# A change to a kernel

A Trainium2 kernel in raw Bass. Each change is traced through the code before it is run; then its result is given, and at the end why.

## The inputs

From the reference program:

~~~python
kernel_name = 'mk_recurrent_d2_jaxref_r4_14fd29'
~~~

The reference program's inputs, by name, type and shape:

~~~text
L0_attn_x: float32 [2, 2048, 256]
L0_attn_Wq: float32 [256, 256]
L0_attn_bq: float32 [256]
L0_attn_Wk: float32 [256, 256]
L0_attn_bk: float32 [256]
L0_attn_Wv: float32 [256, 256]
L0_attn_bv: float32 [256]
L0_attn_Wo: float32 [256, 256]
L0_attn_bo: float32 [256]
L0_attn_layerscale: float32 [256]
L0_ffn_router_weight: float32 [16, 256]
L0_ffn_e_bias: float32 [16]
L0_ffn_gate_w: float32 [16, 128, 256]
L0_ffn_up_w: float32 [16, 128, 256]
L0_ffn_down_w: float32 [16, 256, 128]
L0_ffn_sh_gate_w: float32 [256, 256]
L0_ffn_sh_up_w: float32 [256, 256]
L0_ffn_sh_down_w: float32 [256, 256]
L1_attn_k: float32 [2048, 256]
L1_attn_v: float32 [2048, 256]
L1_ffn_W1: float32 [1024, 256]
L1_ffn_b1: float32 [1024]
L1_ffn_W2: float32 [256, 1024]
L1_ffn_b2: float32 [256]
~~~

## The kernel

This version passes the check below. Parts that the changes do not touch are left out, as marked.

~~~python
from contextlib import ExitStack
import math
import concourse.bass as bass
from concourse import mybir
P = 128
D = 256
KC = D // P
B, S = 2, 2048
T = B * S
TT = T // P
G4 = 4
NCH = TT // G4
CW = G4 * P
E = 16
# ... lines 15 to 17 left out
NE = E + 2
# ... lines 19 to 22 left out
NB = 2048
FF = 1024
EPS = 1e-5
F32 = mybir.dt.float32
F16 = mybir.dt.float16
# ... lines 28 to 31 left out
X_S = 64.0
# ... lines 33 to 38 left out
K_S = 1024.0
GRAM_S = 64.0
QS_S = 16.0
GE_S = 64.0
QK_PS = X_S * WQK_S
VP_PS = X_S * WP_S
def build(nc, a, out):
    with ExitStack() as ctx:
        def sb(name, shape, dt=F32):
            return ctx.enter_context(nc.sbuf_tensor(name, shape, dt))
        def sem(name):
            return ctx.enter_context(nc.semaphore(name))
        def dram(name, shape, dt=F32):
# ... lines 52 to 65 left out
        x_c, s0_c, xn_c, moe_c, x1_c, f_c = (chunks(v) for v in (x_rows, s0_d, xn_d, moe_d, x1_d, f_d))
# ... lines 67 to 70 left out
        reg_x = sb("reg_x", [P, 8192])
        reg_qk = sb("reg_qk", [P, 8192])
        reg_v = sb("reg_v", [P, 4096])
        reg_e = sb("reg_e", [P, NE * 512 + NE * D])
# ... lines 75 to 77 left out
        xT = [f16(reg_x, h * 4096, 4096).rearrange("p (k t) -> p k t", k=KC) for h in range(2)]
        qkT = [f16(reg_qk, h * 4096, 4096).rearrange("p (k t) -> p k t", k=2 * KC) for h in range(2)]
        qsT = [f16(reg_qk, h * 4096, 4096).rearrange("p (k t) -> p k t", k=KC) for h in range(2)]
        vp = [f16(reg_v, h * 2048, 2048).rearrange("p (t e) -> p t e", e=D) for h in range(2)]
        vb = vp
        GU_W, DN_W = NE * 512, NE * D
        gu_all = reg_e[:, 0:GU_W].bitcast(F16).rearrange("p (e h k c) -> p e h k c", h=2, k=KC, c=D)
# ... lines 85 to 93 stand in the diff
        w1T = sb("w1T", [P, KC, FF], F16)
        w2T = sb("w2T", [P, FF // P, D], F16)
# ... lines 96 to 106 left out
        b2_b = sb("b2_b", [P, D])
# ... lines 108 to 121 left out
        xr = sb("xr", [P, 4, D])
        xin = sb("xin", [P, 2, G4, D])
        qk_rows4 = xin[:, :, :, :].rearrange("p a m d -> p (a m d)").bitcast(F16).rearrange(
            "p (r h c) -> p r h c", r=4, h=2)
        stat = sb("stat", [P, 2, G4, 6])
        mv = sb("mv", [P, 2, G4, 2])
        ve = sb("ve", [P, 2, G4])
        rstd = sb("rstd", [P, 2, G4])
        nmr = sb("nmr", [P, 2, G4])
        nn2 = sb("nn2", [P, 2, G4])
        rn2 = sb("rn2", [P, 2, G4])
# ... lines 133 to 135 left out
        xn = reg_w[:, 0:2048].rearrange("p (b m d) -> p b m d", b=2, d=D)
# ... lines 137 to 150 left out
        YR = 4
# ... lines 152 to 154 left out
        sgc = reg_e[:, 4096:4608].rearrange("p (r d) -> p r d", d=D)
# ... lines 156 to 164 stand in the diff
        scores, erank = w1_f[:, 0:512], w1_f[:, 512:1024]
# ... lines 166 to 181 left out
        bank = [ctx.enter_context(nc.psum_tensor(f"bank{i}", [P, 512], F32)) for i in range(8)]
        s_bank, a_bank = bank[:4], bank[4:]
# ... lines 184 to 204 left out
        def spread(ap, axis, n):
            shape = list(ap.shape)
            shape[axis] = n
            return ap.broadcast_to(shape)
# ... lines 209 to 211 left out
        def first_step(c):
            return isinstance(c, int) and c == 0
        def by(eng, n, m, body, head=0, pauses={}):
# ... lines 215 to 229 left out
        def at(k):
            return k + 1 + CR
        def open_(eng, *sems):
            for q in sems:
                eng.sem_inc(q, CR)
        def gate(eng, waits):
            for q, count in waits:
                eng.wait_ge(q, count)
        ld = {n: sem("ld_" + n) for n in ("qk", "o_v", "rw", "gate_up", "down", "sh", "bank", "w12", "small", "vb")}
# ... lines 239 to 246 left out
        ex = {n: sem("ex_" + n) for n in ("turned", "hi", "lo")}
        kn_step = sem("kn_step")
        bias_step = sem("bias_step")
        gram_mm, gram_hi, gram_lo = sem("gram_mm"), sem("gram_hi"), sem("gram_lo")
# ... lines 251 to 302 left out
        bk_ld = [sem(f"bk_ld{i}") for i in range(2)]
        rex_ld = [sem(f"rex_ld{i}") for i in range(4)]
        q4_st = [sem(f"q4_st{i}") for i in range(2)]
        x_ld = [sem(f"x_ld{i}") for i in range(2)] + rex_ld + bk_ld
        X0 = 16
        xn_st = [sem(f"xn_st{i}") for i in range(2)] + q4_st
        XN0 = 16 * (NCH // 4)
        ln = {n: sem("ln_" + n) for n in ("mv", "ve", "rs", "nmr", "xn", "mm", "hi", "lo")}
        rt_mm, rt_sig, rt_step, rt_done = sem("rt_mm"), sem("rt_sig"), sem("rt_step"), sem("rt_done")
        pj = {n: sem(f"pj_{n}") for n in ("mm", "mv", "ve", "rs", "nmr", "qkn", "vhi", "vlo", "qhi", "qlo")}
        qk_turned = [sem(f"qk_turned{i}") for i in range(4)]
        steps = ("xt", "xh", "xl", "gu", "sig", "t1", "h", "tr", "hi", "lo", "dn", "ev")
        shx = {n: sem("shx_" + n) for n in ("gu", "sig", "t1", "h", "hi", "lo", "dn", "ev")}
# ... lines 316 to 318 left out
        rex = {n: sem("rex_" + n) for n in steps}
# ... lines 320 to 329 left out
        xr_st = [sem(f"xr_st{i}") for i in range(4)]
        sh_ld, SH0 = xr_ld, 16 * (TT // 4)
        y_ld = [sem(f"y_ld{i}") for i in range(YR)]
# ... lines 333 to 340 stand in the diff
        mixes = []
        mx_first, mx_act, mx_hi, mx_lo, mx_second, mx_read, mx_evac = (
            sem("mx_" + n) for n in ("first", "act", "hi", "lo", "second", "read", "evac"))
        mx_st = [[sem(f"mx_st{n}{i}") for i in range(2)] for n in ("a", "f")]
        class Mix:
# ... lines 346 to 369 left out
            def step(self, c, j):
                return self.k0 + c * self.nt + j
            def ch(self, c):
                return self.c0 + c
            def st(self, g):
                return 16 * (self.s0 + g) + 16
        THREE = ((0, 0), (1, 0), (0, 1))
# ... lines 377 to 382 left out
        ff_mix = Mix(NCH, FF // P,
# ... lines 384 to 387 left out
        bk_mix = Mix(NCH, NB // P,
                     lambda part, k, j: kbT[part][:, k, j * P:(j + 1) * P],
# ... lines 390 to 396 stand in the diff
        end_pj = [[(pj[n], at((b + 1) * (S // P) - 1)) for n in ("qlo", "vlo")] for b in range(B)]
        end_sc = [(q, 16 * TT) for q in xr_st]
        end_sh = [(shx["ev"], at(SX - 1)), (shx["lo"], at(SX - 1)), (rt_done, 1), (w_lo, W_SLOTS)]
# ... lines 400 to 406 stand in the diff
        @block.sync
        def _(sp):
            def load(dst, src, name, **how):
                sp.dma_start(dst, src, **how).then_inc(ld[name], 16)
            for q in shx_st + rex_st + cb_st + [q for m in mx_st for q in m]:
                sp.sem_inc(q, 16)
# ... lines 413 to 447 left out
                def turn(t, i, g, more):
                    if first_step(t):
                        sp.wait_ge(rt_done, 2)
                    sp.wait_ge(pj["qlo"], at(b * (S // P) + t))
                    sp.dma_start_transpose(qkT_all[:, :, bass.ds(t * P, P)],
                                           qk_rows4[:, i, :, :].rearrange("p h c -> p (h c)")
                                           ).then_inc(qk_turned[i], 16)
# ... lines 455 to 501 left out
            def load_x(n, i):
                sp.dma_start(xin[:, i, :, :], one(x_c, n)).then_inc(q4_ld[i], 16)
# ... lines 504 to 521 left out
            sp.dma_start(st_vb, rows(a["L1_attn_v"])).then_inc(ld["vb"], 16)
            for i in range(2):
                sp.wait_ge(cb_st[i], 16 * (TT // 2) + 16)
            gate(sp, end_mix(at_mix[1]))
            def store_mix(m, dst_c, base, res):
                def store(c, i, g, more):
# ... lines 528 to 551 stand in the diff
                if more:
# ... lines 553 to 556 left out
        def _(pool):
# ... lines 558 to 577 left out
                pool.tensor_tensor(rstd[:, i, :], ve[:, i, :], mhalf[:, :], ALU.pow).then_inc(ln["rs"], 1)
# ... lines 579 to 632 left out
            for b in range(B):
# ... lines 634 to 659 left out
                        scatter(c)
# ... lines 661 to 694 stand in the diff
                    pe.wait_ge(w_lo, s - 2)
                if s == RW:
                    pe.wait_ge(ld["rw"], 16)
                    for k in range(KC):
                        mm = pe.transpose(w_bank(s)[:, k * E:(k + 1) * E], st_rw[:, k * P:(k + 1) * P], ident[0:E, 0:E])
                elif s < WP_SLOT:
                    need, blocks = jobs[s - 1][0:2]
                    pe.wait_ge(ld[need[0]], 16 * {"qk": 2, "o_v": 2, "sh": 3}[need[0]])
# ... lines 703 to 717 left out
            def turn(c, i, b, src, banks, done, free, ready):
                pe.wait_ge(ready[0], ready[1])
                pe.wait_ge(free[0], free[1])
                for m in range(2):
                    for k in range(KC):
                        mm = pe.transpose(banks[b][:, k * D + m * P:k * D + (m + 1) * P],
                                          src[:, 2 * b + m, k * P:(k + 1) * P], ident[:, :])
                mm.then_inc(done, 1)
# ... lines 726 to 831 left out
                def step(c, i, g, more):
                    if i == 0:
                        body[0] = experts(c, RU + 2 if more else RU)
                    es = body[0]
                    if more or i < RU - 3:
                        turn_rows(c + 3, (i + 3) % 4, (RU // 4) * g + (i + 3) // 4)
                    if more or i < RU - 2:
                        gate_up(c + 2, i % 2, es[2 * i + 4:2 * i + 6])
                    if more or i < RU - 1:
                        turn_inner(routed, c + 1, 1 - i % 2)
                    down(c, i % 2, es[2 * i:2 * i + 2])
# ... lines 843 to 850 left out
            def split_expert(k):
                if k in EX_AT:
                    need, blocks, _ = ex_job(EX_AT[k])
                    pe.wait_ge(ld[need], 32)
                    pe.wait_ge(ex["lo"], at(EX_AT[k] - 1))
# ... lines 856 to 867 stand in the diff
                        mm = pe.matmul(s_ps[:, :], m.stat(x, kc, j), m.mov(y, kc, c),
                                       start=(n == 0), stop=(n == len(seq) - 1))
                    mm.then_inc(m.first_done, 1)
                def second(c, i, j):
                    k = m.step(c, j)
                    pe.wait_ge(m.lo_done, at(k))
                    if first_step(c) and rows_ready:
# ... lines 875 to 880 stand in the diff
                            mm = pe.matmul(a_bank[2 * i + q // 2][:, (q % 2) * D:(q % 2 + 1) * D],
# ... lines 882 to 885 left out
                    mm.then_inc(m.second_done, 1)
                def chunk(c, i, g, more):
                    for j in range(m.nt):
                        if j + 2 < m.nt:
                            first(c, j + 2)
                        elif more or i == 0:
                            first(c + 1, j + 2 - m.nt)
# ... lines 893 to 901 stand in the diff
# ... lines 902 to 911 left out
            for b in range(B):
# ... lines 913 to 931 left out
                def tile_ready(j):
                    for t in (range(G4) if j == 0 else [j] if j >= G4 else []):
                        pe.wait_ge(qk_turned[t % 4], 16 * (b * (S // P // 4) + t // 4 + 1))
                    if j < 3:
                        pe.wait_ge(pj["qkn"], at(first_t + S // P - 4 + j))
                def rows_ready(j):
# ... lines 938 to 940 left out
                if b == 0:
                    pe.wait_ge(mx_act, at(at_mix[0].step(S // CW - 1, S // P - 1)))
                    gate(pe, end_ex)
# ... lines 944 to 983 stand in the diff
                  pj["qkn"], pj["vhi"], pj["qhi"], mx_act)
            def copy(out_ap, in_ap, scale, done):
                act.activation(out_ap, in_ap, ACT.Copy, scale=scale).then_inc(done, 1)
            def load_small(dst, src, **how):
                act.dma_start(dst, src, **how).then_inc(ld["small"], 16)
# ... lines 989 to 1009 left out
            def hi_of(c, i, b, banks, dst, scale, turned, done):
                act.wait_ge(turned, at(2 * c + b))
                copy(dst[0][:, :, bass.ds(c * CW + b * D, D)], banks[b][:, :].rearrange("p (k c) -> p k c", k=KC),
                     scale, done)
            def norm(i, done):
                for m in range(G4):
                    ins = act.activation(xn[:, i, m, :], xin[:, i, m, :], ACT.Identity, bias=nmr[:, i, m:m + 1],
                                         scale=rstd[:, i, m:m + 1])
                ins.then_inc(done, 1)
# ... lines 1019 to 1084 left out
                def rows_hi(c, i):
                    act.wait_ge(rex["xt"], at(c))
                    act.wait_ge(rex["gu"], at(c - 2))
                    copy(xgT[0][:, i, :, :], s_bank[2 + i][:, :].rearrange("p (k c) -> p k c", k=KC), X_S, rex["xh"])
# ... lines 1089 to 1093 left out
                def step(c, i, g, more):
                    inner_hi(routed, c, i % 2)
                    if more or i < 3:
                        sigmoid_gate(routed, c + 1, 1 - i % 2)
                    if more or i == 0:
                        rows_hi(c + 3, 1 - i % 2)
                    if not first_step(c):
                        rows_out(c - 1, (i + 3) % 4, g if i else g - 1)
# ... lines 1102 to 1110 left out
            def expert_hi(c, j):
                n = EX_AT.get(S // P * c + j - 3)
                if n is not None:
                    act.wait_ge(ex["turned"], at(n))
                    copy(ex_job(n)[2][0], side_ps, WQK_S, ex["hi"])
            def sigmoid_step(c, j):
                if j % 2 == 0 and not (first_step(c) and j < 4):
                    experts_sigmoid(c * (S // P // 2) + j // 2 - 2, j // 2 % 2)
# ... lines 1119 to 1125 stand in the diff
                            at_chunk(c, i, g)
# ... lines 1127 to 1131 left out
                        act.wait_ge(m.first_done, at(k))
# ... lines 1133 to 1139 stand in the diff
                if store is not None:
# ... lines 1141 to 1143 left out
            for b in range(B):
# ... lines 1145 to 1181 left out
                if b == 0:
# ... lines 1183 to 1229 stand in the diff
        @block.vector
        def _(dve):
# ... lines 1232 to 1234 left out
            dve.memset(nlogs[:, :], -math.log(S)).then_inc(consts, 1)
# ... lines 1236 to 1242 stand in the diff
                                               op1=ALU.subtract)
                if done is not None:
                    ins.then_inc(done, 1)
# ... lines 1246 to 1283 left out
            def moments(src, n, i, c, q, eps):
                for m in range(n):
                    dve.bn_stats(stat[:, i, m, :], src(m))
                dve.drain()
                for m in range(n):
                    ins = dve.bn_aggr(mv[:, i, m, :], stat[:, i, m, :])
                ins.then_inc(q["mv"], 1)
                dve.wait_ge(q["mv"], at(c))
                dve.tensor_scalar(ve[:, i, 0:n], mv[:, i, 0:n, 1], eps, None, ALU.add).then_inc(q["ve"], 1)
# ... lines 1293 to 1295 left out
            def low_of(c, i, b, banks, dst, scale, his, done):
                dve.wait_ge(his, at(2 * c + b))
                cols = bass.ds(c * CW + b * D, D)
                low(dst[1][:, :, cols], banks[b][:, :].rearrange("p (k c) -> p k c", k=KC), scale,
                    dst[0][:, :, cols], done)
            def shifts(c, i, q, per=1):
                dve.wait_ge(q["rs"], at(c))
                dve.wait_ge(q["xn"], at(per * (c - 1) - 1))
                dve.scalar_tensor_tensor(out=nmr[:, i, :], in0=mv[:, i, :, 0], scalar=-1.0, in1=rstd[:, i, :],
                                         op0=ALU.mult, op1=ALU.mult).then_inc(q["nmr"], 1)
# ... lines 1306 to 1322 left out
            def step(ins):
                count[0] += 1
                ins.then_inc(rt_step, 1)
                dve.wait_ge(rt_step, count[0])
# ... lines 1327 to 1488 left out
            def combine(c, j):
# ... lines 1490 to 1492 left out
                pair, turn = c * (S // P // 4) + j // 4, c * (S // P // 2 // YR) + j // 2 // YR
                if not first_step(t):
                    experts_silu(t - 1, 1 - r)
                dve.wait_ge(sh_ld[y], SH0 + 16 * turn + 16)
                dve.wait_ge(y_ld[y], 16 * TOPK * turn + 16 * TOPK)
                dve.wait_ge(cb_st[r], 16 * pair + 16)
                acc = ysh[:, y, :]
                for k in range(TOPK):
                    last = k == TOPK - 1
                    dve.scalar_tensor_tensor(
                        out=cres[:, r, :] if last else acc, in0=yg[:, y, k, :],
# ... lines 1504 to 1510 stand in the diff
                    dve.wait_ge(m.second_done, at(k - 4))
                    dve.tensor_scalar(ah[:, j % 4, :], att[:, j % 2, :], m.split, None, ALU.mult
                                      ).then_inc(m.hi_done, 1)
                    dve.wait_ge(m.hi_done, at(k))
# ... lines 1515 to 1538 stand in the diff
                if n is not None:
                    hi, lo = ex_job(n)[2]
                    dve.wait_ge(ex["hi"], at(n))
# ... lines 1542 to 1544 left out
            def two(ap):
                return spread(ap[:, :].rearrange("p (o d) -> p o d", o=1), 1, 2)
            def half(h, i):
                return a_bank[2 * i + h][:, :].rearrange("p (o d) -> p o d", o=2)
            def evac_attention(m, c, i):
                for h in range(2):
                    ins = dve.scalar_tensor_tensor(out=xin[:, i, 2 * h:2 * h + 2, :], in0=half(h, i),
# ... lines 1552 to 1561 left out
            for b in range(B):
# ... lines 1563 to 1597 left out
                before = end_mix(at_mix[b])
# ... lines 1599 to 1660 stand in the diff
                dve.wait_ge(bk_silu, at(c))
                for h in range(2):
                    ins = dve.scalar_tensor_tensor(out=gl[i][:, 2 * h:2 * h + 2, :], in0=half(h, i),
                                                   scalar=0.5 / (GE_S * K_S), in1=gl[i][:, 2 * h:2 * h + 2, :],
                                                   op0=ALU.mult, op1=ALU.mult)
# ... lines 1666 to 1672 stand in the diff
        "L0_ffn_sh_down_w", "L1_attn_k", "L1_attn_v", "L1_ffn_W1", "L1_ffn_b1", "L1_ffn_W2", "L1_ffn_b2"]
# ... lines 1674 to 1688 left out
~~~

## The check

Each version is built for the chip and then run in the instruction-level simulator with its race detector on. The run must end, and the outputs must be finite and agree with the reference within bounds. A version can fail by a data race, a semaphore race, a deadlock, NaN or inf, wrong values, a read of memory that it has not written, or a refusal by the build. The simulator fills memory that was never written with NaN and refuses most reads of bytes that still belong to an earlier tile. The race detector takes semaphore waits and drains, with what follows from them, as order. Queue order serves between TensorE's matmuls and transposes, except in the row-tile case below; on another engine it does not order a compute instruction's write after an earlier compute instruction's read, whatever the distance. It also counts as data races, when nothing orders them, two engines on one PSUM bank and 32-partition quadrant, reads included; two matmuls from different row tiles of one tiling mode into one bank and quadrant; and two Pool instructions in which different Q7 cores both read or both write the same 16 partitions, the cores being counted from each operand's start partition. A wait on an engine's compute instruction covers its earlier compute instructions. Most reads of SBUF or PSUM bytes last written under another tensor's name are refused, padding included.

## Change 1, to the kernel above

~~~diff
--- before.py
+++ after.py
@@ -85,9 +85,10 @@
         dn_all = reg_e[:, GU_W:GU_W + DN_W].bitcast(F16).rearrange("p (e h c) -> p e h c", h=2, c=D)
         gu = [gu_all[:, :, h, :, :] for h in range(2)]
         dn = [dn_all[:, :, h, :] for h in range(2)]
-        wqkT = [sb(f"wqkT{h}", [P, KC, 2 * D], F16) for h in range(2)]
-        woT = [sb(f"woT{h}", [P, KC, D], F16) for h in range(2)]
-        wv = [sb(f"wv{h}", [P, KC, D], F16) for h in range(2)]
+        wqk_all = sb("wqk_all", [P, 2, KC, 2 * D], F16)
+        wov_all = sb("wov_all", [P, 4, KC, D], F16)
+        wqkT = [wqk_all[:, h, :, :] for h in range(2)]
+        woT, wv = ([wov_all[:, 2 * n + h, :, :] for h in range(2)] for n in range(2))
         wpT = [sb(f"wpT{h}", [P, KC, D], F16) for h in range(2)]
         kbT = [sb(f"kbT{h}", [P, KC, NB], F16) for h in range(2)]
         gram = [sb(f"gram{h}", [P, KC, D], F16) for h in range(2)]
@@ -156,9 +157,16 @@
         qkn = reg_w[:, 0:1024].rearrange("p (r c) -> p r c", c=2 * D)
         qkT_all = reg_qk[:, :].bitcast(F16).rearrange("p (x t) -> p x t", t=S)
         buf_e = [reg_e[:, i * 1024:(i + 1) * 1024].rearrange("p (m d) -> p m d", d=D) for i in range(8)]
-        sin, gin, qsb = buf_e[0:2], buf_e[2:4], buf_e[6:8]
+        sin, gin = buf_e[0:2], buf_e[2:4]
         fbuf, tbuf, gl, xl = buf_e[0:2], buf_e[2:4], buf_e[4:6], buf_e[6:8]
-        junk = reg_e[:, 8192:8192 + G4 * D].rearrange("p (m d) -> p m d", d=D)
+        ff_out = buf_e[4:6]
+        xn3 = [reg_e[:, i * 1024:(i + 1) * 1024].rearrange("p (m d) -> p m d", d=D) for i in range(6, 9)]
+        qs = wqk_all[:, :, :, :].rearrange("p h k d -> p (h k d)").bitcast(F32).rearrange("p (m d) -> p m d", d=D)
+        q_rows = wov_all[:, :, :, :].rearrange("p m h d -> p m (h d)").rearrange("p m (h d) -> p m h d", h=2)
+        x_halves = xr[:, :, :].rearrange("p m d -> p (m d)").bitcast(F16).rearrange("p (m h d) -> p m h d", m=G4, h=2)
+        xT_all = reg_x[:, :].bitcast(F16).rearrange("p (x t) -> p x t", t=T)
+        qsT_all = reg_qk[:, :].bitcast(F16).rearrange("p (x t) -> p x t", t=T)
+        junk = [w[:, :, :].rearrange("p k d -> p (k d)").bitcast(F32) for w in wpT]
         st_vb = reg_e[:, 9216:9216 + 4096].rearrange("p (n d) -> p n d", d=D)
         w1_f = w1T[:, :, :].rearrange("p k n -> p (k n)").bitcast(F32)
         w2_f = w2T[:, :, :].rearrange("p k n -> p (k n)").bitcast(F32)
@@ -333,8 +341,10 @@
         cb_step, cb_sig, cb_done = sem("cb_step"), sem("cb_sig"), sem("cb_done")
         cb_st = [sem(f"cb_st{i}") for i in range(2)]
         rt_sel, rt_cnt = sem("rt_sel"), sem("rt_cnt")
-        q4 = {n: sem("q4_" + n) for n in ("m2", "x1", "mv", "ve", "rs", "nmr", "xn", "t1", "h1", "l1",
-                                         "gm", "nn", "rn", "qs", "t2", "h2", "l2")}
+        q4 = {n: sem("q4_" + n) for n in ("m2", "x1", "mv", "ve", "rs", "nmr", "xn", "h1", "l1",
+                                         "gm", "nn", "rn", "qs", "h2", "l2")}
+        x_turned, XT0 = qk_turned, 16 * B * (S // P // 4)
+        q_turned, QT0 = sh_ld, 2 * SH0
         g_ld = [sem(f"g_ld{i}") for i in range(2)]
         q4_ld = [sem(f"q4_ld{i}") for i in range(2)]
         vb_hi, vb_lo = sem("vb_hi"), sem("vb_lo")
@@ -390,7 +400,7 @@
                      lambda part, k, c: qsT[part][:, k, bass.ds(c * CW, CW)],
                      THREE, lambda part, j: vb[part][:, j, :], THREE,
                      ACT.Gelu, 1.0 / (QS_S * K_S), None, GE_S)
-        bk_tanh, bk_silu = sem("bk_tanh"), sem("bk_silu")
+        bk_b2, bk_tanh, bk_silu = sem("bk_b2"), sem("bk_tanh"), sem("bk_silu")
         block = ctx.enter_context(nc.Block())
         end_x = [(ln["lo"], at(2 * NCH - 1)), (w_lo, WP_SLOT)]
         end_ex = [(ex["lo"], at(EX_JOBS - 1)), (ex["hi"], at(EX_JOBS - 1))]
@@ -400,7 +410,6 @@
         end_rt = [(rt_done, 2)]
         end_mo = [(rex["ev"], at(NSLOT_T // 2 - 1))] + [(q, 16 * (NSLOT_T // 4) + 16) for q in rex_st]
         end_late = [(w_hi, BIAS_SLOT + len(late_jobs)), (w_lo, W_SLOTS + LATE_LO), (kn_step, 3 * KC)]
-        end_q4 = [(q4["l2"], at(2 * NCH - 1))]
         VB_N = NB // P // NCH
         def end_mix(m):
             return [(m.evac_done, at(m.ch(m.nch - 1)))] + [(q, m.st(m.nch // 2)) for q in m.stored]
@@ -528,24 +537,55 @@
                     sp.wait_ge(m.evac_done, at(m.ch(c)))
                     sp.dma_start(one(dst_c, base + c), res(i)).then_inc(m.stored[i], 16)
                 return store
-            def x1_out(c, i, g, more):
+            def turn_x(c):
+                if c == 0:
+                    sp.wait_ge(gram_mm, 1)
+                for t in range(G4):
+                    sp.wait_ge(q4["l1"], at(2 * c + t // 2))
+                    sp.dma_start_transpose(xT_all[:, :, c * CW + t * P:c * CW + (t + 1) * P],
+                                           x_halves[:, t, :, :].rearrange("p h d -> p (h d)")).then_inc(x_turned[t], 16)
+            def turn_queries(c):
+                for t in range(G4):
+                    sp.wait_ge(q4["l2"], at(2 * c + t // 2))
+                    sp.dma_start_transpose(qsT_all[:, :, c * CW + t * P:c * CW + (t + 1) * P],
+                                           q_rows[:, t, :, :].rearrange("p h d -> p (h d)")).then_inc(q_turned[t], 16)
+            def x1_out(c):
+                i = c % 2
                 sp.wait_ge(q4["x1"], at(c))
                 sp.dma_start(one(x1_c, c), xin[:, i, :, :]).then_inc(q4_st[i], 16)
-                if more:
+                if c + 2 < NCH:
                     load_parts(c + 2, i)
-                    sp.wait_ge(q4["xn"], at(c))
-                    sp.wait_ge(q4_st[i], XN0 + 16 * g + 16)
-                    load_x(c + 2, i)
-            by(sp, NCH, 2, x1_out)
+            def next_x(c):
+                i = c % 2
+                sp.wait_ge(q4["xn"], at(c - 2))
+                sp.wait_ge(q4_st[i], XN0 + 16 * (c // 2))
+                load_x(c, i)
+            ff_store = store_mix(ff_mix, f_c, 0, lambda i: ff_out[i])
+            x1_out(0)
+            next_x(2)
+            turn_x(0)
+            x1_out(1)
+            for c in range(NCH):
+                if c + 3 < NCH:
+                    next_x(c + 3)
+                if c + 1 < NCH:
+                    turn_x(c + 1)
+                if c + 2 < NCH:
+                    x1_out(c + 2)
+                if c:
+                    ff_store(c - 1, (c - 1) % 2, None, None)
+                    turn_queries(c - 1)
+            ff_store(NCH - 1, 1, None, None)
             for i in range(2):
                 sp.wait_ge(q4_st[i], XN0 + 16 * (NCH // 2))
-            by(sp, NCH, 2, store_mix(ff_mix, f_c, 0, lambda i: fbuf[i]))
             gate(sp, end_mix(ff_mix))
             def load2(n, i):
                 sp.dma_start(gl[i], one(f_c, n)).then_inc(bk_ld[i], 16)
                 sp.dma_start(xl[i], one(x1_c, n)).then_inc(bk_ld[i], 16)
             load2(0, 0)
+            sp.wait_ge(q4["qs"], at(NCH - 1))
             load2(1, 1)
+            turn_queries(NCH - 1)
             final = store_mix(bk_mix, out_c, 0, lambda i: fbuf[i])
             def out_rows(c, i, g, more):
                 final(c, i, g, more)
@@ -661,34 +701,36 @@
                 else:
                     for c in range(YR, TT):
                         gather(c)
-            def second_block(c, i, g, more):
+            def row_powers(c):
+                i = c % 2
                 pool.wait_ge(q4["ve"], at(c))
                 pool.wait_ge(q4["xn"], at(c - 2))
                 pool.tensor_tensor(rstd[:, i, :], ve[:, i, :], mhalf[:, :], ALU.pow).then_inc(q4["rs"], 1)
-            def query_norms(c, i, g, more):
-                pool.wait_ge(q4["nn"], at(c))
+            def query_powers(c):
+                i = c % 2
+                pool.wait_ge(q4["nn"], at(2 * c + 1))
                 pool.wait_ge(q4["qs"], at(c - 2))
                 pool.tensor_tensor(rn2[:, i, :], nn2[:, i, :], mhalf[:, :], ALU.pow).then_inc(q4["rn"], 1)
-            def gated(c, i, g):
-                pool.wait_ge(g_ld[i], 32 * g + 32)
+            def gated(c):
+                i = c % 2
+                pool.wait_ge(g_ld[i], 32 * (c // 2) + 32)
                 pool.tensor_tensor(gin[i], gin[i], sin[i], ALU.mult).then_inc(q4["m2"], 1)
-            def both(c, i, g, more):
-                if more:
-                    gated(c + 2, i, g + 1)
-                if more or i == 0:
-                    second_block(c + 1, 1 - i, None, None)
-                if not first_step(c):
-                    query_norms(c - 1, 1 - i, None, None)
-            gated(0, 0, 0)
-            second_block(0, 0, None, None)
-            gated(1, 1, 0)
-            by(pool, NCH, 2, both, head=2)
-            query_norms(NCH - 1, 1, None, None)
+            gated(0)
+            row_powers(0)
+            gated(1)
+            row_powers(1)
+            gated(2)
+            for c in range(NCH):
+                if c + 2 < NCH:
+                    row_powers(c + 2)
+                if c + 3 < NCH:
+                    gated(c + 3)
+                query_powers(c)
         @block.tensor
         def _(pe):
             pe.wait_ge(ready_id, 5)
             pe.wait_ge(consts, 1)
-            open_(pe, ln["mm"], ex["turned"], shx["gu"], shx["dn"], *(rex[n] for n in ("gu", "tr", "dn")), rex["xt"], q4["t1"], q4["gm"], q4["t2"],
+            open_(pe, ln["mm"], ex["turned"], shx["gu"], shx["dn"], *(rex[n] for n in ("gu", "tr", "dn")), rex["xt"], q4["gm"],
                   pj["mm"], mx_first, mx_second)
             def turn_weights(s):
                 if s >= 3:
@@ -856,12 +898,14 @@
                     for n, w in enumerate(blocks):
                         mm = pe.transpose(bank[3][:, n * P:(n + 1) * P], w, ident[:, :])
                     mm.then_inc(ex["turned"], 1)
-            def mix(m, at_step=None, tile_ready=None, rows_ready=None):
+            def mix(m, at_step=None, tile_ready=None, rows_ready=None, chunk_ready=None, sums_free=None, side=None):
                 def first(c, j):
                     k = m.step(c, j)
                     s_ps, back = m.s_ps(j)
                     if first_step(c) and tile_ready:
                         tile_ready(j)
+                    if chunk_ready and j == 0:
+                        chunk_ready(c)
                     pe.wait_ge(m.act_done, at(k - back))
                     seq = [(kc, q) for kc in range(KC) for q in m.pass1]
                     for n, (kc, (x, y)) in enumerate(seq):
@@ -875,6 +919,8 @@
                         rows_ready(j)
                     if j == 0:
                         pe.wait_ge(m.evac_read, at(m.ch(c - 2)))
+                        if sums_free:
+                            sums_free(c)
                     for q in range(G4):
                         for n, (x, y) in enumerate(m.pass2):
                             part = (ah, al)[x]
@@ -893,9 +939,11 @@
                         second(c, i, j)
                         if at_step:
                             at_step(m.nt * c + j)
+                        if side:
+                            side(c, i, j)
                 first(0, 0)
                 first(0, 1)
-                by(pe, m.nch, 2, chunk, head=2 if tile_ready else 0)
+                by(pe, m.nch, 2, chunk, head=m.nch - 2 if side else 2 if tile_ready else 0)
             def late_round():
                 pe.wait_ge(kn_step, 3 * KC)
                 for j, (blocks, hi, lo, scale) in enumerate(late_jobs):
@@ -944,40 +992,43 @@
                     routed_experts()
                     before = end_mo
             pe.wait_ge(mx_evac, at(at_mix[1].ch(S // CW - 2)))
-            def turn1(c, i):
-                for b in range(2):
-                    turn(c, i, b, xn[:, i, :, :], s_bank[0:2], q4["t1"],
-                         (q4["l1"], at(2 * (c - 1) + b)), (q4["xn"], at(c)))
-            def turn2(c, i):
-                for b in range(2):
-                    turn(c, i, b, qsb[i], s_bank[2:4], q4["t2"],
-                         (q4["l2"], at(2 * (c - 1) + b)), (q4["qs"], at(c)))
-            def second_block(c, i, g, more):
-                pe.wait_ge(q4["l1"], at(2 * c + 1))
-                pe.wait_ge(q4["nn"], at(c - 1))
-                for m in range(G4):
-                    for n, (k, (x, y)) in enumerate([(k, p) for k in range(KC) for p in THREE]):
-                        mm = pe.matmul(a_bank[m][:, 0:D], xT[x][:, k, bass.ds(c * CW + m * P, P)], gram[y][:, k, :],
-                                       start=(n == 0), stop=(n == 5))
-                mm.then_inc(q4["gm"], 1)
-                if more or i == 0:
-                    turn1(c + 1, 1 - i)
-                if not first_step(c):
-                    turn2(c - 1, 1 - i)
+            def rows_turned(c):
+                for t in range(G4):
+                    pe.wait_ge(x_turned[t], XT0 + 16 * (c + 1))
+            def products_read(c):
+                if c == 0:
+                    pe.wait_ge(gram_lo, 1)
+                else:
+                    pe.wait_ge(q4["nn"], at(2 * (c - 1) + 1))
+            def gram_products(c, i, j):
+                if not 2 <= j < 2 + G4:
+                    return
+                t = j - 2
+                if t == 0:
+                    pe.wait_ge(mx_read, at(ff_mix.ch(c - 1)))
+                    pe.wait_ge(gram_lo, 1)
+                for n, (k, (x, y)) in enumerate([(k, p) for k in range(KC) for p in THREE]):
+                    mm = pe.matmul(a_bank[2 * (1 - i) + t // 2][:, (t % 2) * D:(t % 2 + 1) * D],
+                                   xT[x][:, k, c * CW + t * P:c * CW + (t + 1) * P], gram[y][:, k, :],
+                                   start=(n == 0), stop=(n == 5))
+                if t % 2:
+                    mm.then_inc(q4["gm"], 1)
+            def queries_turned(c):
+                for t in range(G4):
+                    pe.wait_ge(q_turned[t], 16 * (c + 1) + QT0)
+            def last_products_read(c):
+                if first_step(c):
+                    pe.wait_ge(q4["nn"], at(2 * NCH - 1))
             for k in range(KC):
                 seq = [(m, p) for m in range(NB // P) for p in THREE]
                 for n, (m, (x, y)) in enumerate(seq):
                     mm = pe.matmul(a_bank[0][:, k * D:(k + 1) * D], kn[x][m // KN][:, m % KN, k * P:(k + 1) * P],
                                    kn[y][m // KN][:, m % KN, :], start=(n == 0), stop=(n == len(seq) - 1))
             mm.then_inc(gram_mm, 1)
-            turn1(0, 0)
-            pe.wait_ge(gram_lo, 1)
-            by(pe, NCH, 2, second_block, head=2)
-            turn2(NCH - 1, 1)
-            gate(pe, end_q4)
-            mix(ff_mix)
+            mix(ff_mix, chunk_ready=rows_turned, sums_free=products_read, side=gram_products)
             pe.wait_ge(vb_lo, NCH)
-            mix(bk_mix)
+            pe.wait_ge(q4["nn"], at(2 * NCH - 1))
+            mix(bk_mix, chunk_ready=queries_turned)
         @block.scalar
         def _(act):
             open_(act, ln["xn"], ln["hi"], ex["hi"], *(m[n] for m in (shx, rex) for n in ("sig", "hi", "ev")), rex["xh"], cb_sig, q4["xn"], vb_hi, q4["h1"], q4["qs"], q4["h2"], bk_tanh,
@@ -1119,7 +1170,7 @@
             def store_rows(b, c, i):
                 act.wait_ge(mx_evac, at(at_mix[b].ch(c)))
                 act.dma_start(one(s0_c, b * (S // CW) + c), xin[:, i, :, :]).then_inc(at_mix[b].stored[i], 16)
-            def mix(m, at_chunk=None, store=None, at_step=None):
+            def mix(m, at_chunk=None, store=None, at_step=None, side=None):
                 def chunk(c, i, g, more):
                     for j in range(m.nt):
                         if j == 6 and at_chunk:
@@ -1133,7 +1184,9 @@
                         act.wait_ge(m.lo_done, at(k - 2))
                         act.activation(att[:, j % 2, :], m.s_ps(j)[0][:, :], m.func,
                                        bias=m.bias(j) if m.bias else 0.0, scale=m.scale).then_inc(m.act_done, 1)
-                by(act, m.nch, 2, chunk, head=2 if store is not None else 0)
+                        if side:
+                            side(c, j)
+                by(act, m.nch, 2, chunk, head=m.nch - 2 if side else 2 if store is not None else 0)
                 if at_step:
                     for j in range(4):
                         at_step(m.nch, j)
@@ -1183,47 +1236,75 @@
                     routed_experts()
                     before = end_mo
             gate(act, before)
-            def hi_rows(c, i):
-                for b in range(2):
-                    hi_of(c, i, b, s_bank[0:2], xT, X_S, q4["t1"], q4["h1"])
-            def hi_queries(c, i):
-                for b in range(2):
-                    hi_of(c, i, b, s_bank[2:4], qsT, QS_S, q4["t2"], q4["h2"])
-            def norm_x1(c, i):
+            def norm_x1(c):
+                i = c % 2
                 act.wait_ge(q4["nmr"], at(c))
-                act.wait_ge(q4["t1"], at(2 * (c - 2) + 1))
-                act.wait_ge(q4["nn"], at(c - 2))
-                act.wait_ge(q4["qs"], at(c - 2))
-                norm(i, q4["xn"])
-            def queries(c, i):
+                act.wait_ge(q4["nn"], at(2 * (c - 3) + 1))
+                act.wait_ge(q4["qs"], at(c - 3))
+                for m in range(G4):
+                    ins = act.activation(xn3[c % 3][:, m, :], xin[:, i, m, :], ACT.Identity, bias=nmr[:, i, m:m + 1],
+                                         scale=rstd[:, i, m:m + 1])
+                ins.then_inc(q4["xn"], 1)
+            def rows_hi(c, b):
+                act.wait_ge(q4["xn"], at(c))
+                for t in (2 * b, 2 * b + 1):
+                    act.wait_ge(x_turned[t], XT0 + 16 * c)
+                copy(x_halves[:, 2 * b:2 * b + 2, 0, :], xn3[c % 3][:, 2 * b:2 * b + 2, :], 1.0, q4["h1"])
+            def scale_queries(c):
+                i = c % 2
                 act.wait_ge(q4["rn"], at(c))
-                act.wait_ge(q4["t2"], at(2 * (c - 2) + 1))
+                act.wait_ge(q4["l2"], at(2 * (c - 1) + 1))
                 for m in range(G4):
-                    ins = act.activation(qsb[i][:, m, :], xn[:, i, m, :], ACT.Copy, scale=rn2[:, i, m:m + 1])
+                    ins = act.activation(qs[:, m, :], xn3[c % 3][:, m, :], ACT.Copy, scale=rn2[:, i, m:m + 1])
                 ins.then_inc(q4["qs"], 1)
-            def second_block(c, i, g, more):
-                hi_rows(c, i)
-                if not (isinstance(c, int) and c < 2):
-                    hi_queries(c - 2, i)
-                if not first_step(c):
-                    queries(c - 1, 1 - i)
-                if more or i == 0:
-                    norm_x1(c + 1, 1 - i)
-            norm_x1(0, 0)
+            def queries_hi(c, b):
+                act.wait_ge(q4["qs"], at(c))
+                for t in (2 * b, 2 * b + 1):
+                    act.wait_ge(q_turned[t], QT0 + 16 * c)
+                copy(q_rows[:, 2 * b:2 * b + 2, 0, :], qs[:, 2 * b:2 * b + 2, :], 1.0, q4["h2"])
+            def bank_hi(c):
+                act.wait_ge(ld["vb"], 16)
+                copy(vb[0][:, c * VB_N:(c + 1) * VB_N, :], st_vb[:, c * VB_N:(c + 1) * VB_N, :], K_S, vb_hi)
+            def ff_rows(c):
+                i = c % 2
+                act.wait_ge(mx_second, at(ff_mix.step(c, FF // P - 1)))
+                act.wait_ge(ff_mix.stored[i], ff_mix.st(c // 2))
+                for h in range(2):
+                    ins = act.activation(ff_out[i][:, 2 * h:2 * h + 2, :],
+                                         a_bank[2 * i + h][:, :].rearrange("p (o d) -> p o d", o=2), ACT.Copy,
+                                         scale=1.0 / GE_S)
+                ins.then_inc(mx_read, 1)
+                act.wait_ge(mx_read, at(ff_mix.ch(c)))
+                act.sem_inc(mx_evac, 1)
+            def side(c, j):
+                if j == 1 and c:
+                    scale_queries(c - 1)
+                elif j == 2 and c:
+                    ff_rows(c - 1)
+                elif j in (3, 4) and c:
+                    queries_hi(c - 1, j - 3)
+                if j == 5:
+                    bank_hi(c)
+                elif j == 7 and c + 2 < NCH:
+                    norm_x1(c + 2)
+                elif j == 0 and 0 < c < NCH - 1:
+                    for b in range(2):
+                        rows_hi(c + 1, b)
+            norm_x1(0)
             act.wait_ge(gram_mm, 1)
             copy(gram[0][:, :, :], a_bank[0][:, :].rearrange("p (k c) -> p k c", k=KC), GRAM_S / (K_S * K_S), gram_hi)
-            by(act, NCH, 2, second_block, head=2)
-            hi_queries(NCH - 2, 0)
-            queries(NCH - 1, 1)
-            hi_queries(NCH - 1, 1)
-            gate(act, end_q4)
-            def bank_hi(c, i, g):
-                act.wait_ge(ld["vb"], 16)
-                rows_c = bass.ds(c * VB_N, VB_N)
-                copy(vb[0][:, rows_c, :], st_vb[:, rows_c, :], K_S, vb_hi)
-            mix(ff_mix, bank_hi)
+            for b in range(2):
+                rows_hi(0, b)
+            norm_x1(1)
+            for b in range(2):
+                rows_hi(1, b)
+            mix(ff_mix, side=side)
+            scale_queries(NCH - 1)
+            ff_rows(NCH - 1)
+            for b in range(2):
+                queries_hi(NCH - 1, b)
             def tanh_half(c, i, g):
-                act.wait_ge(bk_ld[i], X0 + 32 * g + 32)
+                act.wait_ge(bk_b2, at(c))
                 act.wait_ge(bk_silu, at(c - 2))
                 act.activation(tbuf[i], gl[i], ACT.Tanh, scale=0.5).then_inc(bk_tanh, 1)
             mix(bk_mix, tanh_half)
@@ -1236,7 +1317,7 @@
             open_(dve, ex["lo"], *(ln[n] for n in ("mv", "ve", "nmr", "lo")),
                   *(pj[n] for n in ("mv", "ve", "nmr", "vlo", "qlo")),
                   shx["t1"], shx["h"], *(rex[n] for n in ("t1", "h", "lo")), rex["xl"], cb_step, cb_done,
-                  *(q4[n] for n in ("x1", "mv", "ve", "nmr", "l1", "nn", "l2")), bk_silu,
+                  *(q4[n] for n in ("x1", "mv", "ve", "nmr", "l1", "nn", "l2")), bk_b2, bk_silu,
                   mx_hi, mx_lo, mx_read, mx_evac)
             def low(out_ap, in_ap, scale, hi_ap, done=None):
                 ins = dve.scalar_tensor_tensor(out=out_ap, in0=in_ap, scalar=scale, in1=hi_ap, op0=ALU.mult,
@@ -1504,7 +1585,7 @@
                         scalar=w4[:, k, bass.ds(t, 1)], in1=acc, op0=ALU.mult, op1=ALU.add).then_inc(cb_step, 1)
                     if not last:
                         dve.wait_ge(cb_step, TOPK * t + k + 1 + CR)
-            def mix(m, evac, at_chunk=None, at_step=None):
+            def mix(m, evac, at_chunk=None, at_step=None, side=None, bias=None):
                 def split(c, j):
                     k = m.step(c, j)
                     dve.wait_ge(m.act_done, at(k))
@@ -1515,24 +1596,31 @@
                     low(al[:, j % 4, :], att[:, j % 2, :], m.split, ah[:, j % 4, :], m.lo_done)
                 def chunk(c, i, g, more):
                     for j in range(2, m.nt):
+                        if j == 3 and bias:
+                            bias(c, i, g)
                         if j == 7 and at_chunk:
                             at_chunk(c, i, g)
                         split(c, j)
                         if at_step:
                             at_step(c, j)
+                        if side:
+                            side(c, j)
                     if more or i == 0:
                         for j in range(2):
                             split(c + 1, j)
                             if at_step:
                                 at_step(c + 1, j)
-                    dve.wait_ge(m.second_done, at(m.step(c, m.nt - 1)))
-                    dve.wait_ge(m.stored[i], m.st(g))
-                    evac(m, c, i)
+                            if side:
+                                side(c + 1, j)
+                    if evac:
+                        dve.wait_ge(m.second_done, at(m.step(c, m.nt - 1)))
+                        dve.wait_ge(m.stored[i], m.st(g))
+                        evac(m, c, i)
                 for j in range(2):
                     split(0, j)
                     if at_step:
                         at_step(0, j)
-                by(dve, m.nch, 2, chunk, head=2 if at_step is expert_lo else 0)
+                by(dve, m.nch, 2, chunk, head=m.nch - 2 if side else 2 if at_step is expert_lo else 0)
             def expert_lo(c, j):
                 k = S // P * c + j
                 n = EX_AT.get(k - 2)
@@ -1599,62 +1687,92 @@
                 if b == 0:
                     routed_experts()
                     before = end_mo
-            def add_up(c, i, g):
+            def add_up(c):
+                i = c % 2
                 dve.wait_ge(q4["m2"], at(c))
-                dve.wait_ge(q4_ld[i], 16 * g + 16)
+                dve.wait_ge(q4_ld[i], 16 * (c // 2) + 16)
                 dve.tensor_tensor(xin[:, i, :, :], xin[:, i, :, :], gin[i], ALU.add).then_inc(q4["x1"], 1)
+            def row_stats(c):
+                i = c % 2
                 dve.wait_ge(q4["x1"], at(c))
-                moments(lambda m: xin[:, i, m, :], G4, i, c, q4, EPS)
-            def lo_rows(c, i):
-                for b in range(2):
-                    low_of(c, i, b, s_bank[0:2], xT, X_S, q4["h1"], q4["l1"])
-            def lo_queries(c, i):
-                for b in range(2):
-                    low_of(c, i, b, s_bank[2:4], qsT, QS_S, q4["h2"], q4["l2"])
-            def second_block(c, i, g, more):
-                if more or i == 0:
-                    shifts(c + 1, 1 - i, q4)
-                if more:
-                    add_up(c + 2, i, g + 1)
-                dve.wait_ge(q4["gm"], at(c))
+                for m in range(G4):
+                    dve.bn_stats(stat[:, i, m, :], xin[:, i, m, :])
+            def row_moments2(c):
+                i = c % 2
+                dve.drain()
+                for m in range(G4):
+                    ins = dve.bn_aggr(mv[:, i, m, :], stat[:, i, m, :])
+                ins.then_inc(q4["mv"], 1)
+                dve.wait_ge(q4["mv"], at(c))
+                dve.tensor_scalar(ve[:, i, :], mv[:, i, :, 1], EPS, 1.0 / (X_S * X_S), ALU.add, ALU.mult
+                                  ).then_inc(q4["ve"], 1)
+            def rows_lo2(c, b):
+                dve.wait_ge(q4["h1"], at(2 * c + b))
+                low(x_halves[:, 2 * b:2 * b + 2, 1, :], xn3[c % 3][:, 2 * b:2 * b + 2, :], 1.0,
+                    x_halves[:, 2 * b:2 * b + 2, 0, :], q4["l1"])
+            def queries_lo(c, b):
+                dve.wait_ge(q4["h2"], at(2 * c + b))
+                low(q_rows[:, 2 * b:2 * b + 2, 1, :], qs[:, 2 * b:2 * b + 2, :], 1.0,
+                    q_rows[:, 2 * b:2 * b + 2, 0, :], q4["l2"])
+            def norms(c, b):
+                i = c % 2
+                dve.wait_ge(q4["gm"], at(2 * c + b))
                 dve.wait_ge(q4["rn"], at(c - 2))
-                for m in range(G4):
-                    ins = dve.tensor_tensor_reduce(out=junk[:, m, :], in0=a_bank[m][:, 0:D], in1=xn[:, i, m, :],
-                                                   scale=1.0 / (X_S * GRAM_S * NB), scalar=0.0, op0=ALU.mult,
-                                                   op1=ALU.add, accum_out=nn2[:, i, m:m + 1])
+                for m in (2 * b, 2 * b + 1):
+                    ins = dve.tensor_tensor_reduce(out=junk[m % 2], in0=a_bank[2 * (1 - i) + b][:, (m % 2) * D:(m % 2 + 1) * D],
+                                                   in1=xn3[c % 3][:, m, :], scale=1.0 / (QS_S * QS_S * GRAM_S * NB),
+                                                   scalar=0.0, op0=ALU.mult, op1=ALU.add,
+                                                   accum_out=nn2[:, i, m:m + 1])
                 ins.then_inc(q4["nn"], 1)
-                if more or i == 0:
-                    lo_rows(c + 1, 1 - i)
-                if not first_step(c):
-                    lo_queries(c - 1, 1 - i)
-            add_up(0, 0, 0)
+            def bank_lo(c):
+                dve.wait_ge(vb_hi, at(c))
+                low(vb[1][:, c * VB_N:(c + 1) * VB_N, :], st_vb[:, c * VB_N:(c + 1) * VB_N, :], K_S,
+                    vb[0][:, c * VB_N:(c + 1) * VB_N, :], vb_lo)
+            def side(c, j):
+                if c + 2 < NCH:
+                    if j == 2:
+                        add_up(c + 2)
+                    elif j == 3:
+                        row_stats(c + 2)
+                    elif j == 4:
+                        row_moments2(c + 2)
+                    elif j == 5:
+                        shifts(c + 2, c % 2, q4)
+                if j in (4, 6) and c:
+                    queries_lo(c - 1, j // 2 - 2)
+                if j in (5, 7):
+                    norms(c, j // 2 - 2)
+                if j in (0, 1) and c + 1 < NCH:
+                    rows_lo2(c + 1, j)
+                if j == 7:
+                    bank_lo(c)
+            add_up(0)
             gate(dve, before)
             for i in range(2):
                 dve.wait_ge(cb_st[i], 16 * (TT // 2) + 16)
+            row_stats(0)
+            row_moments2(0)
+            add_up(1)
             shifts(0, 0, q4)
-            add_up(1, 1, 0)
-            lo_rows(0, 0)
+            row_stats(1)
+            row_moments2(1)
             dve.wait_ge(gram_hi, 1)
             low(gram[1][:, :, :], a_bank[0][:, :].rearrange("p (k c) -> p k c", k=KC), GRAM_S / (K_S * K_S),
                 gram[0][:, :, :], gram_lo)
-            by(dve, NCH, 2, second_block, head=2)
-            lo_queries(NCH - 1, 1)
-            def evac_ffn(m, c, i):
-                for h in range(2):
-                    ins = dve.scalar_tensor_tensor(out=fbuf[i][:, 2 * h:2 * h + 2, :], in0=half(h, i),
-                                                   scalar=1.0 / GE_S, in1=two(b2_b), op0=ALU.mult, op1=ALU.add)
-                ins.then_inc(m.evac_read, 1)
-                dve.wait_ge(m.evac_read, at(m.ch(c)))
-                dve.sem_inc(m.evac_done, 1)
-            gate(dve, end_q4)
-            def bank_lo(c, i, g):
-                dve.wait_ge(vb_hi, at(c))
-                rows_c = bass.ds(c * VB_N, VB_N)
-                low(vb[1][:, rows_c, :], st_vb[:, rows_c, :], K_S, vb[0][:, rows_c, :], vb_lo)
-            mix(ff_mix, evac_ffn, bank_lo)
+            for b in range(2):
+                rows_lo2(0, b)
+            shifts(1, 1, q4)
+            for b in range(2):
+                rows_lo2(1, b)
+            mix(ff_mix, None, side=side)
+            for b in range(2):
+                queries_lo(NCH - 1, b)
+            def add_bias2(c, i, g):
+                dve.wait_ge(bk_ld[i], X0 + 32 * g + 32)
+                dve.tensor_tensor(gl[i], gl[i], spread(b2_b[:, :].rearrange("p (o d) -> p o d", o=1), 1, G4), ALU.add
+                                  ).then_inc(bk_b2, 1)
             def silu2(c, i, g):
                 dve.wait_ge(bk_tanh, at(c))
-                dve.wait_ge(bk_ld[i], X0 + 32 * g + 32)
                 dve.scalar_tensor_tensor(out=gl[i], in0=tbuf[i], scalar=1.0, in1=gl[i], op0=ALU.add, op1=ALU.mult
                                          ).then_inc(bk_silu, 1)
             def evac_bank(m, c, i):
@@ -1666,7 +1784,7 @@
                 ins.then_inc(m.evac_read, 1)
                 dve.wait_ge(m.evac_read, at(m.ch(c)))
                 dve.tensor_tensor(fbuf[i], gl[i], xl[i], ALU.add).then_inc(m.evac_done, 1)
-            mix(bk_mix, evac_bank, silu2)
+            mix(bk_mix, evac_bank, silu2, bias=add_bias2)
 _INS = ["L0_attn_x", "L0_attn_Wq", "L0_attn_bq", "L0_attn_Wk", "L0_attn_bk", "L0_attn_Wv", "L0_attn_bv",
         "L0_attn_Wo", "L0_attn_bo", "L0_attn_layerscale", "L0_ffn_router_weight", "L0_ffn_e_bias",
         "L0_ffn_gate_w", "L0_ffn_up_w", "L0_ffn_down_w", "L0_ffn_sh_gate_w", "L0_ffn_sh_up_w",
~~~

### Trace

1. Hunks in the diff's order.
- `wqkT`, `woT` and `wv` become views of `wqk_all` and `wov_all`.
- New views: three-slot `xn3` (reg_e 6144–9216), `qs` over `wqk_all`, `q_rows` over `wov_all`, `x_halves` over `xr`, `xT_all`, `qsT_all`, and `junk` over `wpT`. `ff_out` is `buf_e[4:6]`.
- Semaphores: q4 `t1`/`t2` go, `x_turned` reuses `qk_turned`, `q_turned` reuses `sh_ld`, and `bk_b2` is new.
- SP: `turn_x` and `turn_queries` (DMA transposes), with x1 stores and loads interleaved with the FFN stores.
- Pool: powers and gating as static loops.
- PE: PE transposes go; gram products run inside `ff_mix` through `side`.
- ACT: hi halves, `scale_queries`, `ff_rows` and `bank_hi` run in `side`.
- DVE: lo halves, norms and statistics run in `side`; b2 moves to the last mix.

2. Shapes. `NCH` = 8, `TT` = 32, `G4` = 4. `qs`: 2·2·512 F16 is 1024 F32, which is 4×256. `q_rows`: 4·512 F16, split into h=2, d=256. `x_halves`: `xr` holds 1024 F32, so 2048 F16, which is 4·2·256. `xT_all`: 16384 F16 over 4096 gives x=4, ordered h then k. A source row of 512 columns ordered h, k, p transposes to x = 2h+k, which matches `xT[h][:, k, ...]`. `xn3` ends at 9216, where `st_vb` starts. These agree.

3. Scales. `ve` is (var+eps)/64², so `rstd` carries X_S and `xn3` = 64·xn. Gram products carry X_S·GRAM_S, and the norm multiplies by another X_S and divides by QS_S²·GRAM_S·NB. Hence `rn2` = QS_S/X_S over the norm, and `qs` = QS_S·q. That equals the old scaling.

4. Semaphore bases. `qk_turned[i]` gets 4 transposes per b, so 2·4·16 = 128 = XT0. `sh_ld`: in `combine` the largest `turn` is 3·2+1 = 7, so its final wait is 128+128 = 256 = QT0. `q4_st` for `next_x(2)`: 32+16, the store of chunk 0. All close.

5. PSUM. Chunk c's sums use a_bank 2i and 2i+1; gram products of chunk c use 2(1-i) and 2(1-i)+1. Can products overwrite unread sums? `pe.wait_ge(mx_read, at(ff_mix.ch(c - 1)))` follows ACT's read. Can the sums of c+1 overwrite unread products? `sums_free` waits `nn` at 2c+1. While DVE reads the b=0 bank, PE writes the b=1 bank. Two groups of one bank are sequential, so the second `start` clears bits of a finished group only. This closes.

6. `junk` is rewritten by `norms(c, 1)` after `norms(c, 0)`. Each later split waits on DVE's own `m.hi_done`, which covers earlier DVE instructions. This closes.

7. The single row buffer `x_halves`. Its protocol is: ACT `rows_hi(c, b)` waits `x_turned[t]` at `XT0 + 16 * c` (transposes of c-1 finished) and writes the hi half; DVE `rows_lo2(c, b)` waits `h1` at 2c+b, writes the lo half, and raises `l1`; SP `turn_x(c)` waits `l1` at 2c + t//2 and reads both halves. Is each called exactly once per c and b?
ACT: before the mix, c = 0 and 1. In side, `elif j == 0 and 0 < c < NCH - 1:` calls `rows_hi(c+1)`, so c+1 = 2..7. Once each.
DVE: before the mix, `rows_lo2(0, b)` then, after `shifts(1, 1, q4)`, `rows_lo2(1, b)`. In side, `if j in (0, 1) and c + 1 < NCH:` calls `rows_lo2(c + 1, j)` with no `0 < c`.

8. First trips of DVE's side. `mix` issues `split(0, 0)` and then `side(0, 0)`: j = 0, c+1 = 1 < 8, so `rows_lo2(1, 0)` runs a second time. `side(0, 1)` runs `rows_lo2(1, 1)` again. Its wait on `h1` at 2+b is already met, so nothing new holds it.
Values of `l1` above CR: 2 after chunk 0, 4 after the first pass on chunk 1, 6 after the repeat. The true chunk 2 then brings 7 and 8.

9. Is the repeated write ordered against SP's read? `turn_x(1)` waits `l1` at 2 and 3, that is 3 and 4 above CR, met by the first pass. It therefore starts DMA reads of `x_halves[:, t, :, :]`, lo half included, without waiting for the repeat.
In the other direction the repeat follows `split(0, 0)`, which waits `act_done` for step 0. Of the transposes, PE's `first(0, 0)` waits only for those of chunk 0: `rows_turned(0)`, x_turned at 144. `rows_turned(1)` is reached at j = 6 of chunk 0, after the DVE has passed `side(0, 1)`. The waits inside `gram_products` and `norms` come at j = 2 or later.
No path leads from the transposes of chunk 1 to the repeated lo write, nor from the repeat to those transposes. A DMA read and a DVE write of the same `xr` bytes are unordered. Identical values do not supply an order.

10. A second effect. `turn_x(2)` waits `l1` at 4 and 5, that is 5 and 6 above CR, which the repeat itself delivers. So SP may transpose chunk 2's columns while ACT's `rows_hi(2, b)` is still to write the hi half. `rows_hi(2)` waits `x_turned` at 160, the end of `turn_x(1)`, not of `turn_x(2)`. That is another race, and stale rows would land in `xT`. Every later lo count is ahead by two.

11. Does something stop the run earlier? Before the mix: ACT `rows_hi(1)` waits `turn_x(0)`, which needs `gram_mm` and `l1` of chunk 0; `next_x(2)` needs `xn(0)`; DVE's `shifts(1)` needs Pool's `row_powers(1)`, which follows `gated(1)`. No cycle appears. `by` is left out, but at_mix has four chunks and already used head=2, and its dict lookups need integer chunk numbers; head=6 with eight chunks has the same form. `l1` has increments from DVE alone, in queue order, so the miscount is not of itself a race between increments.

12. Remaining places. `load2(0, 0)` overwrites `xn3[0]` after `end_mix(ff_mix)`, which follows `scale_queries(6)` and `scale_queries(7)` on ACT. `load2(1, 1)` waits `qs` of chunk 7. ACT's `mx_read`/`mx_evac` increments are followed by bk's through `act_done`. These close.

13. Weighing. The repeated `rows_lo2(1, b)` is fixed by the static loop bounds, and its conflict with the chunk 1 transposes holds on every schedule. Wrong values would come from the same miscount but only through accesses already racing. The forecast is a data race on `xr`.

Verdict before the run: it fails with a data race (chance of passing: 4 in 100).

### Result

The version passed the check. It also gave the right result on a Trainium2 chip.

## Why change 1 passed

A near version failed with a data race:

~~~text
RaceCondition: Single-core race (core 0)
WRITE(wpT0) without proper synchronization with prior op WRITE(wpT0) which is DVE instruction #1323, but this WRITE is only synchronized with DVE instructions through #1320.
Prior Instruction I-16207 : DVE TENSOR_TENSOR_REDUCE wait:S[q4_rn]>=3 out=[dt.float32@wpT0_set:[[256, 128], [1, 256]], dt.float32@nn2_set:[[8, 128], [1, 1]]] in=[dt.float32@bank6_set:[[512, 128], [1, 256]], dt.float32@reg_e_set+6144:[[13824, 128], [1, 256]], 0, 0.000000029802322387695313] isa_opcode=174 verify=True op_name=TENSOR_TENSOR_REDUCE rd1_en=True subdim=0 shape=CustomDveShape.TTSS imm2=0.0 row=1 perf_max=0 stateful=False 
[cut]
~~~

From that version to this one:

~~~diff
--- before.py
+++ after.py
@@ -167,5 +167,5 @@
         xT_all = reg_x[:, :].bitcast(F16).rearrange("p (x t) -> p x t", t=T)
         qsT_all = reg_qk[:, :].bitcast(F16).rearrange("p (x t) -> p x t", t=T)
-        junk = wpT[0][:, :, :].rearrange("p k d -> p (k d)").bitcast(F32)
+        junk = [w[:, :, :].rearrange("p k d -> p (k d)").bitcast(F32) for w in wpT]
         st_vb = reg_e[:, 9216:9216 + 4096].rearrange("p (n d) -> p n d", d=D)
         w1_f = w1T[:, :, :].rearrange("p k n -> p (k n)").bitcast(F32)
@@ -345,5 +345,5 @@
                                          "gm", "nn", "rn", "qs", "h2", "l2")}
         x_turned, XT0 = qk_turned, 16 * B * (S // P // 4)
-        q_turned, QT0 = xr_st, 16 * TT
+        q_turned, QT0 = sh_ld, 2 * SH0
         g_ld = [sem(f"g_ld{i}") for i in range(2)]
         q4_ld = [sem(f"q4_ld{i}") for i in range(2)]
@@ -1720,5 +1720,5 @@
                 dve.wait_ge(q4["rn"], at(c - 2))
                 for m in (2 * b, 2 * b + 1):
-                    ins = dve.tensor_tensor_reduce(out=junk, in0=a_bank[2 * (1 - i) + b][:, (m % 2) * D:(m % 2 + 1) * D],
+                    ins = dve.tensor_tensor_reduce(out=junk[m % 2], in0=a_bank[2 * (1 - i) + b][:, (m % 2) * D:(m % 2 + 1) * D],
                                                    in1=xn3[c % 3][:, m, :], scale=1.0 / (QS_S * QS_S * GRAM_S * NB),
                                                    scalar=0.0, op0=ALU.mult, op1=ALU.add,
~~~

The weak spot is the scratch output of the norms. `norms(c, b)` issues two TENSOR_TENSOR_REDUCE instructions in a row with no wait between them. In the near version both wrote `junk`, which was `wpT0` alone.

The message names a WRITE of `wpT0` that follows DVE instruction #1323, itself a write of `wpT0`, while DVE order is known only through #1320. The named instruction reads `bank6` and `reg_e_set+6144`, which is row m=0 with i=0 and b=0. Its `S[q4_rn]>=3` puts it in chunk 0. The second write is likely the m=1 row of the same call.

The deciding rule comes from the stated check and the message: on DVE, queue order alone does not order two writes. `out=junk[m % 2]` sends m=0 to `wpT0` and m=1 to `wpT1`.

The next use of either buffer is `norms(c, 1)` at j=7. `split(c, 6)` runs before it and waits on DVE's own `m.hi_done`, which covers the earlier reductions. No printed line reads `junk`; the results go to separate `nn2` columns.

The row buffer `x_halves` also holds, because each lo half is written once per chunk.

The trace in hindsight. Step 8 went wrong. It says `mix` issues `split(0, 0)` and then `side(0, 0)`, but the prologue of DVE's `mix` is only `split(0, j)` with `at_step(0, j)`; the change adds no `side` there. `side` is called inside `chunk` for j from 2 and, for j = 0 and 1, as `side(c + 1, j)`. So it meets j = 0 and 1 only with its own c from 1 to 7, and `rows_lo2` runs for chunks 2 to 7, each once. The trace assumed the call without reading the prologue.

Steps 9 and 10 fall with it, as do step 13 and the miscount that step 11 speaks of. `l1` stands at 4 above CR after chunk 1, so `turn_x(2)`, which needs 5 and 6, waits for the real chunk 2. The passing version has neither named race.

Step 6 is right about the two calls of `norms`, but never looked at the two adjacent writes inside one call, where `junk[m % 2]` decides.

To carry over. When a side function is threaded through a pipelined loop, list every call site, the prologue included, before counting its trips. For back-to-back DVE instructions with a dead output, check that each pair writes different bytes or has a wait or an explicit drain between.
